# A change to a kernel

A Trainium2 kernel in Tile for eight cores. Each change is traced through the code before it is run; then its result is given, and at the end why.

## The inputs

From the reference program:

~~~python
kernel_name = 'mk_adj_preln_d2_adj_r2_ae166f'
~~~

The reference program's inputs, by name, type and shape, before any split over the cores:

~~~text
x: bfloat16 [1354, 512]
adj: bfloat16 [1354, 1354]
L0_gnn_W1: bfloat16 [512, 64]
L0_gnn_W2: bfloat16 [64, 64]
L0_gnn_W3: bfloat16 [512, 64]
L0_gnn_U1_0: bfloat16 [512, 512]
L0_gnn_U1_1: bfloat16 [512, 512]
L0_gnn_U2_0: bfloat16 [512, 512]
L0_gnn_U2_1: bfloat16 [512, 512]
L0_gnn_gamma: bfloat16 [512]
L0_gnn_beta: bfloat16 [512]
~~~

## The kernel

This version passes the check below.

~~~python
from contextlib import ExitStack
from collections import deque
from itertools import chain
import numpy as np
import concourse.bass as bass
import concourse.tile as tile
from concourse import mybir
from concourse.masks import make_identity
N = 1354
D = 512
DA = 64
C = 8
R = 170
S = 176
H = 88
H1 = R - H
NQ = C * S
KC = 11
L7 = N - 7 * R
NB = R - 128
BR = 3 * NB
BF = mybir.dt.bfloat16
F32 = mybir.dt.float32
I32 = mybir.dt.int32
ALU = mybir.AluOpType
ACT = mybir.ActivationFunctionType
AX = mybir.AxisListType
GROUPS = [list(range(8))]
P_TOP = 0.9
EPS = 1e-5
T_LO = 14490
NBIT = 11
HD = D // 2
PE_STEP = 1.35
ACT_STEP = 0.7
SIDE = 1.0 + 2.0**-10
UNIT = 1 << 16
def input_shard_spec():
    return {}
def kernel(tc, ins, outs):
    nc = tc.nc
    out = outs[0]
    x, adj = ins["x"], ins["adj"]
    W1, W2, W3 = ins["L0_gnn_W1"], ins["L0_gnn_W2"], ins["L0_gnn_W3"]
    U10, U11 = ins["L0_gnn_U1_0"], ins["L0_gnn_U1_1"]
    U20, U21 = ins["L0_gnn_U2_0"], ins["L0_gnn_U2_1"]
    gamma, beta = ins["L0_gnn_gamma"], ins["L0_gnn_beta"]
    pid = nc.sync.partition_id()
    why = "the index is below 8, so the rows stay inside the tensor"
    off = nc.s_assert_within(pid * R, min_val=0, max_val=7 * R, skip_runtime_bounds_check_because=why)
    off2 = nc.s_assert_within(
        pid * R + (L7 - ((pid + 1) // C) * (R - L7)), min_val=L7, max_val=N - (R - L7),
        skip_runtime_bounds_check_because=why,
    )
    row_ok = np.ones((C, 2, H), np.float32)
    row_ok[:, 1, H1:] = 0.0
    row_ok[7, 1, L7 - H :] = 0.0
    row_ok_t = nc.inline_tensor(row_ok.transpose(0, 2, 1).reshape(C * H, 2).copy(), name="row_ok")
    ET = mybir.EngineType
    with (
        tc.sbuf_pool(name="sb", bufs=1) as sb,
        tc.psum_pool(name="ps", bufs=1) as ps,
        tc.manual_schedule(engines={ET.PE, ET.Activation, ET.DVE, ET.Pool}),
    ):
        nc.scalar.preload_act_table_set("natural_log_exp_and_others")
        xm = sb.tile([H, 2, D], BF, name="xm")
        nc.gpsimd.memset(xm[64:H, 1, :], 0.0)
        def alloc_kt(nm):
            kt = sb.tile([DA + 1, NQ + 128], BF, name="kt" + nm)
            return kt, kt[0:DA, 0:NQ].rearrange("k (a r j) -> k a r j", a=2, r=C)
        def opened(dst, sems=1):
            stack = ExitStack()
            cc = stack.enter_context(tc.collective(replica_groups=GROUPS, shared_outs=[dst], sems=sems))
            return stack, cc
        kts = [alloc_kt("0"), alloc_kt("1")]
        kt_open = opened(kts[0][1])
        ident = sb.tile([128, 128], BF, name="ident")
        make_identity(nc, ident[:])
        identf = sb.tile([128, 128], F32, name="identf")
        make_identity(nc, identf[:])
        def own_rows(dst, src, width, eng):
            eng.dma_start(dst[:, 0, 0:width], src[bass.ds(off, H), :])
            eng.dma_start(dst[0 : L7 - H, 1, 0:width], src[bass.ds(off + H, L7 - H), :])
            eng.dma_start(dst[L7 - H : H1, 1, 0:width], src[bass.ds(off2, R - L7), :])
        own_rows(xm, x, D, nc.sync)
        w13 = sb.tile([128, 4, 128], BF, name="w13")
        nc.scalar.dma_start(w13[:, :, 0:DA], W3.rearrange("(c p) k -> p c k", p=128))
        nc.scalar.dma_start(w13[:, :, DA:128], W1.rearrange("(c p) k -> p c k", p=128))
        w2 = sb.tile([128, DA], BF, name="w2")
        nc.scalar.dma_start(w2[DA:128, :], W2[:, :])
        raw = sb.tile([H, 2, 8 * R], BF, name="raw")
        nc.gpsimd.memset(raw[:, :, N : 8 * R], 0.0)
        nc.gpsimd.memset(raw[64:H, 1, :], 0.0)
        own_rows(raw, adj, N, nc.sync)
        rok = sb.tile([H, 2], F32, name="rok")
        nc.sync.dma_start(rok[:], row_ok_t[bass.ds(pid * H, H), :])
        epst = sb.tile([128, 1], F32, name="epst")
        nc.vector.memset(epst[:], EPS)
        ones = sb.tile([128, 128], BF, name="ones")
        nc.vector.memset(ones[:], 1.0)
        onef = sb.tile([128, 1], F32, name="onef")
        nc.vector.memset(onef[:], 1.0)
        onesf = sb.tile([H, 128], F32, name="onesf")
        nc.gpsimd.memset(onesf[:], 1.0)
        def big(dt=F32):
            return ps.tile([128, 3, 512 if dt is F32 else 1024], dt, name="big", tag="big")
        def two():
            return ps.tile([128, 2, 512], F32, name="two", tag="two")
        def one(shape=(128, 512), dt=F32, tag="one", bufs=2):
            return ps.tile(list(shape), dt, name=tag, tag=tag, bufs=bufs)
        def tiny(shape):
            return one(shape, F32, "lb", 1)
        def rstd_of(rstd, mv):
            nc.scalar.activation(rstd, mv, ACT.Ln, bias=epst[0:H])
            nc.scalar.activation(rstd, rstd, ACT.Exp, scale=-0.5)
        def stats(mv, st, src):
            nc.vector.bn_stats(st, src)
            nc.vector.bn_aggr(mv, st)
        def aug(nm):
            kt = kts[int(nm)][0]
            nc.gpsimd.memset(kt[0:DA, NQ:], 0.0)
            nc.gpsimd.memset(kt[DA : DA + 1, 0:NQ], 0.0)
            v = kt[DA : DA + 1, 704:NQ].rearrange("p (r j) -> p r j", r=C)
            nc.gpsimd.memset(v[:, :, H1:H], -1e30)
            nc.gpsimd.memset(v[:, 7, L7 - H : H], -1e30)
            nc.gpsimd.memset(kt[DA : DA + 1, NQ:], -1e30)
            qt = sb.tile([DA + 1, S], BF, name="qt" + nm)
            nc.gpsimd.memset(qt[DA : DA + 1, :], 1.0)
            qb = sb.tile([DA + 1, 3, BR], BF, name="qb" + nm)
            nc.gpsimd.memset(qb[:], 0.0)
            for q in range(3):
                nc.gpsimd.memset(qb[DA : DA + 1, q, q * NB : (q + 1) * NB], 1.0)
            return kt, qt, qb
        att_in = [aug("0")]
        hg = sb.tile([H, 2, 640], BF, name="hg")
        hn = sb.tile([H, D], BF, name="hn")
        h = hg[:, :, 0:D]
        st0 = sb.tile([H, 2, 6], F32, name="st0")
        mv0 = sb.tile([H, 2, 2], F32, name="mv0")
        rstd0 = sb.tile([H, 2], F32, name="rstd0")
        nb0 = sb.tile([H, 1], F32, name="nb0")
        for a in range(2):
            stats(mv0[:, a, :], st0[:, a, :], xm[:, a, :])
        rstd_of(rstd0[:], mv0[:, :, 1])
        nc.vector.tensor_scalar(nb0[:], mv0[:, 1, 0:1], rstd0[:, 1:2], -1.0, op0=ALU.mult, op1=ALU.mult)
        nc.vector.tensor_scalar(
            hn[:], xm[:, 0, :], mv0[:, 0, 0:1], rstd0[:, 0:1], op0=ALU.subtract, op1=ALU.mult
        )
        nc.scalar.activation(hg[:, 1, 0:D], xm[:, 1, :], ACT.Relu, bias=nb0[:], scale=rstd0[:, 1:2])
        nc.vector.tensor_scalar_max(hg[:, 0, 0:D], hn[:], 0.0)
        def transpose_own(dst, src, engs):
            for c2 in range(2):
                pt = one((128, 2, 2, 128), BF)
                for a in range(2):
                    for cc in range(2):
                        c = c2 * 2 + cc
                        nc.tensor.transpose(
                            pt[:, cc, a, 0:H], src[:, a, c * 128 : (c + 1) * 128], ident[0:H, 0:H]
                        )
                engs[c2](
                    dst[:, c2 * 2 : c2 * 2 + 2, :].rearrange("p c (a i) -> p c a i", a=2),
                    pt[:, :, :, 0:H],
                )
        hT = sb.tile([128, 4, S], BF, name="hT")
        transpose_own(hT, hg, (nc.scalar.copy, nc.vector.tensor_copy))
        pq = one()
        for c in range(4):
            nc.tensor.matmul(pq[:, 0:S], w13[:, c, :], hT[:, c, :], start=c == 0, stop=c == 3)
        kq = sb.tile([128, S], BF, name="kq")
        nc.vector.tensor_copy(kq[0:DA, :], pq[0:DA, 0:S])
        def gather(dst, src, pat, **kw):
            with tc.collective(replica_groups=GROUPS, shared_outs=[dst], sems=1) as cc:
                (recv,) = cc.sems
                cc.remote_dma_broadcast_einops(dst, src, remote_sem=recv, **pat, **kw)
                cc.wait_inc(recv, 16, acquire=[dst])
        def gather_rows(dst, src):
            with tc.collective(replica_groups=GROUPS, shared_outs=[dst[:]], sems=2) as cc:
                for a in range(2):
                    da = dst[a * 64 : (a + 1) * 64]
                    cc.remote_dma_broadcast_einops(
                        da, src[:, a, :], remote_sem=cc.sems[a],
                        repeat="R (x c) f -> S (R x) c f", sizes={"c": KC},
                    )
                for a in range(2):
                    cc.wait_inc(cc.sems[a], 16, acquire=[dst[a * 64 : (a + 1) * 64]])
        def gather_kt(opened_, dst, src):
            stack, cc = opened_
            (recv,) = cc.sems
            cc.remote_dma_broadcast_einops(
                dst, src, remote_sem=recv, repeat="R k (a j) -> S k a R j", sizes={"a": 2}
            )
            cc.wait_inc(recv, 16, acquire=[dst])
            stack.close()
        gather_kt(kt_open, kts[0][1], kq[0:DA, :])
        nc.scalar.copy(kq[DA:128, :], pq[DA:128, 0:S])
        blk = sb.tile([128, 3, NB], F32, name="blk")
        for q in range(3):
            nc.vector.tensor_tensor(blk[:, q, :], identf[:, 0:NB], identf[:, NB : 2 * NB], ALU.add)
            nc.vector.tensor_tensor(blk[:, q, :], blk[:, q, :], identf[:, 2 * NB : BR], ALU.add)
        blk2 = blk[0:BR].rearrange("p a b -> p (a b)")
        def set_qb(qt, qb, eng):
            for q in range(3):
                eng(qb[0:DA, q, q * NB : (q + 1) * NB], qt[0:DA, 128:R])
        adjm = sb.tile([H, 2, NQ], BF, name="adjm")
        gap = adjm[:, :, 704:NQ].rearrange("p a (r j) -> p a r j", r=C)
        for a2 in range(2):
            nc.gpsimd.memset(gap[:, a2, :, H1:H], 0.0)
        for a2 in range(2):
            rv = raw[:, a2, :].rearrange("p (r i) -> p r i", r=C)
            for a, (j0, w) in enumerate(((0, H), (H, H1))):
                nc.vector.tensor_scalar(
                    adjm[:, a2, a * 704 : (a + 1) * 704].rearrange("p (r j) -> p r j", r=C)[:, :, 0:w],
                    rv[:, :, j0 : j0 + w], rok[:, a2 : a2 + 1], None, op0=ALU.mult,
                )
        rs = sb.tile([H, 2, 2], F32, name="rs")
        mT = sb.tile([128, KC, S], BF, name="mT")
        pq2 = one()
        nc.tensor.matmul(pq2[0:DA, 0:S], w2[DA:128, :], kq[DA:128, :], start=True, stop=True)
        nc.scalar.copy(att_in[0][1][0:DA, :], pq2[0:DA, 0:S])
        set_qb(att_in[0][1], att_in[0][2], nc.vector.tensor_copy)
        pn = one((128, 2, 128))
        for a in range(2):
            for c in range(4):
                nc.tensor.matmul(
                    pn[0:H, a, 0:DA], hT[:, c, a * H : (a + 1) * H], w13[:, c, 0:DA],
                    start=c == 0, stop=c == 3,
                )
            nc.tensor.matmul(
                pn[0:H, a, DA:128], kq[DA:128, a * H : (a + 1) * H], w2[DA:128, :],
                start=True, stop=True,
            )
        nc.scalar.copy(hg[:, :, D:640], pn[0:H, :, :])
        for a in range(2):
            nc.scalar.activation(
                mT[0:H].rearrange("p c i -> p (c i)")[:, 0:NQ], adjm[:, a, :], ACT.Copy,
                accum_out=rs[:, 0, a : a + 1],
            )
        adjc = sb.tile([128, KC, S], BF, name="adjc")
        with tc.collective(replica_groups=GROUPS, shared_outs=[adjc[:]], sems=4) as cc:
            for a2 in range(2):
                for a in range(2):
                    cc.remote_dma_broadcast_einops(
                        adjc[a2 * 64 : (a2 + 1) * 64, :, a * H : (a + 1) * H],
                        adjm[:, a2, a * 704 : (a + 1) * 704],
                        remote_sem=cc.sems[2 * a2 + a],
                        rearrange="R (x c) (S j) -> S (R x) c j", sizes={"c": KC},
                    )
            for a2 in range(2):
                for a in range(2):
                    cc.wait_inc(
                        cc.sems[2 * a2 + a], 16,
                        acquire=[adjc[a2 * 64 : (a2 + 1) * 64, :, a * H : (a + 1) * H]],
                    )
        HG = sb.tile([128, KC, 640], BF, name="HG", tag="HG")
        gather_rows(HG, hg)
        u10, u11, u20, u21 = [
            sb.tile([128, 4, D], BF, name=nm) for nm in ("u10", "u11", "u20", "u21")
        ]
        gam = sb.tile([H, D], BF, name="gam")
        bet = sb.tile([H, D], BF, name="bet")
        def load_late():
            for t, u in ((u10, U10), (u11, U11), (u21, U21), (u20, U20)):
                nc.scalar.dma_start(t[:], u.rearrange("(c p) k -> p c k", p=128))
            nc.scalar.dma_start(gam[:], gamma[:].partition_broadcast(H))
            nc.scalar.dma_start(bet[:], beta[:].partition_broadcast(H))
        adjT = sb.tile([128, KC, S], BF, name="adjT")
        s2 = sb.tile([128, KC, S], BF, name="s2")
        SF = sb.tile([128, KC, 2, C, H], BF, name="SF")
        SFv = SF[:].rearrange("p c a r (x b) -> p c (a r x) b", x=8)
        def adjacency():
            for c4 in range(0, KC, 4):
                n = min(4, KC - c4)
                item, pt = yield from hold("one", lambda: one((128, 4, 256), BF))
                for q in range(n):
                    for a in range(2):
                        nc.tensor.transpose(
                            pt[:, q, a * H : (a + 1) * H], adjm[:, a, c4 + q : NQ : KC], ident[0:H, 0:H]
                        )
                later(item, 0.65, lambda c4=c4, n=n, pt=pt: nc.scalar.copy(
                    adjT[:, c4 : c4 + n, :], pt[:, 0:n, 0:S]
                ))
                yield 0.35
            yield from until(item)
        def gather_sf():
            with tc.collective(replica_groups=GROUPS, shared_outs=[SF[:]], sems=2) as cc:
                for a in range(2):
                    cc.remote_dma_broadcast_einops(
                        SF[:, :, a], s2[:, :, a * H : (a + 1) * H], remote_sem=cc.sems[a],
                        repeat="R p c i -> S p c R i",
                    )
                for a in range(2):
                    cc.wait_inc(cc.sems[a], 16, acquire=[SF[:, :, a]])
        att_in.append(aug("1"))
        evq = deque()
        closing = []
        spare = [None]
        def warm(n):
            for _ in range(n):
                nc.tensor.matmul(spare[0][:, 0, :], ident[:], HG[:, 0, 0:512], start=True, stop=True)
        rings = {"one": (2, []), "two": (1, []), "spare": (1, [])}
        def hold(tag, alloc):
            n, ring = rings[tag]
            while (len(ring) >= n and not ring[-n][0]) or (closing and tag == "one"):
                yield None
            item = [False, 0.0, None]
            ring.append(item)
            return item, alloc()
        def later(item, cost, fn):
            item[1], item[2] = cost, fn
            evq.append(item)
        def until(item):
            while not item[0]:
                yield None
        def evacuate(budget):
            while evq and budget > 0.0:
                item = evq.popleft()
                budget -= item[1]
                item[2]()
                item[0] = True
        step = [0]
        def from_step(k):
            while step[0] < k:
                yield None
        def settle():
            evacuate(1e9)
        ea = sb.tile([128, NQ], BF, name="ea")
        fa = sb.tile([128, NQ], BF, name="fa")
        eb = sb.tile([BR, 512], BF, name="eb")
        fb = sb.tile([BR, 512], BF, name="fb")
        eT = sb.tile([128, KC, S], BF, name="eT")
        nc.gpsimd.memset(eT[:, :, R:S], 1.0)
        tT = sb.tile([128, S], BF, name="tT")
        nc.gpsimd.memset(tT[:, R:S], 1.0)
        def keep_warm(rhs, n):
            if n <= 0:
                return
            pw = big()[:, 0, :]
            for _ in range(n):
                nc.tensor.matmul(pw, ident[0 : rhs.shape[0], :], rhs, start=True, stop=True)
        def e_transposed():
            for c0 in (0, 6):
                n = min(6, KC - c0)
                item, pt = yield from hold("one", lambda: one((128, 1024), BF))
                for c in range(c0, c0 + n):
                    nc.tensor.transpose(
                        pt[:, (c - c0) * 128 : (c - c0 + 1) * 128], ea[:, c:NQ:KC], ident[:]
                    )
                later(item, 0.7, lambda c0=c0, n=n, pt=pt: nc.scalar.copy(
                    eT[:, c0 : c0 + n, 0:128], pt[:, 0 : n * 128].rearrange("p (c f) -> p c f", c=n)
                ))
                yield 0.4
            item, pt = yield from hold("one", lambda: one((128, 4, 128), BF))
            for cl in range(4):
                nc.tensor.transpose(
                    pt[:, cl, 0:BR], eb[:, cl * 128 : (cl + 1) * 128], ident[0:BR, 0:BR]
                )
            def copies():
                nc.scalar.copy(
                    eT[:, 0:8, 128:R].rearrange("p (s c) r -> p c s r", s=2),
                    pt[:, :, 0 : 2 * NB].rearrange("p c (s r) -> p c s r", s=2),
                )
                nc.scalar.copy(eT[:, 8:11, 128:R], pt[:, 0:3, 2 * NB : BR])
            later(item, 0.7, copies)
            yield 0.25
        fs = sb.tile([128, NQ], BF, name="fs")
        def attention(idx, works, mid=None):
            kt, qt, qb = att_in[idx]
            nm = str(idx)
            cth = sb.tile([128, 2], F32, name="cth" + nm)
            nth = sb.tile([128, 1], F32, name="nth" + nm)
            w0 = sb.tile([128, 1], F32, name="w0" + nm)
            cnt = sb.tile([128, 1], F32, name="cnt" + nm)
            half = 1 << 7
            t2 = sb.tile([128, 3], I32, name="t2" + nm)
            tm = sb.tile([128, 3], I32, name="tm" + nm)
            t_first = T_LO + (1 << (NBIT - 1))
            nc.vector.memset(t2[:, 0:1], (t_first - half) * UNIT)
            nc.vector.memset(t2[:, 1:3], t_first * UNIT)
            thf, taf, tbf = [t2[:, i : i + 1].bitcast(F32) for i in range(3)]
            mass = sb.tile([128, 2], F32, name="mass" + nm)
            g2 = sb.tile([128, 3], F32, name="g2" + nm)
            nc.vector.memset(g2[:], 0.0)
            la = big()
            for g, (c0, w) in enumerate(((0, 512), (512, 512), (1024, 384))):
                nc.tensor.matmul(la[:, g, 0:w], qt[:, 0:128], kt[:, c0 : c0 + w], start=True, stop=True)
            lb = one((128, 512), F32, "lb", 1)
            for q in range(3):
                for cl in range(4):
                    c = 4 * q + cl
                    col = kt[:, c:NQ:KC] if c < KC else kt[:, NQ : NQ + 128]
                    nc.tensor.matmul(
                        lb[0:BR, cl * 128 : (cl + 1) * 128], qb[:, q, :], col,
                        start=q == 0 and cl == 0, stop=q == 2, skip_group_check=True,
                    )
            late = mid() if mid else None
            laf = la[:].rearrange("p g f -> p (g f)")[:, 0:NQ]
            m = sb.tile([128, 8], F32, name="m" + nm)
            for g, w in enumerate((512, 512, 384)):
                nc.vector.reduce_max(m[:, 4 + g : 5 + g], la[:, g, 0:w], axis=AX.X)
            nc.vector.reduce_max(m[:, 0:1], m[:, 4:7], axis=AX.X)
            nc.vector.tensor_scalar(m[:, 1:2], m[:, 0:1], -1.0, None, op0=ALU.mult)
            z = sb.tile([128, 2], F32, name="z" + nm)
            nc.scalar.activation(ea[:], laf, ACT.Exp, bias=m[:, 1:2], accum_out=z[:, 0:1])
            nc.vector.reduce_max(m[0:BR, 2:3], lb[0:BR, :], axis=AX.X)
            if late:
                late()
            pm = one()
            nc.tensor.transpose(pm[0:1, 0:BR], m[0:BR, 2:3], identf[0:BR, 0:BR])
            mrow = sb.tile([1, 3, NB], F32, name="mrow" + nm)
            nc.vector.reduce_max(
                mrow[:, 0, :], pm[0:1, 0:BR].rearrange("p (s r) -> p r s", s=3), axis=AX.X
            )
            if idx:
                for _ in range(3):
                    nc.tensor.matmul(pm[:, 128:512], ident[:], HG[:, 0, 0:384], start=True, stop=True)
            nc.vector.tensor_copy(mrow[:, 1:3, :], mrow[:, 0:1, :].broadcast_to([1, 2, NB]))
            pm2 = one()
            nc.tensor.matmul(
                pm2[0:BR, 0:1], mrow[:].rearrange("p a b -> p (a b)"), onef[0:1, :], start=True, stop=True
            )
            nc.scalar.mul(m[0:BR, 3:4], pm2[0:BR, 0:1], -1.0)
            if idx:
                for _ in range(4):
                    nc.tensor.matmul(pm2[:, 128:512], ident[:], HG[:, 0, 0:384], start=True, stop=True)
            nc.scalar.activation(
                eb[:], lb[0:BR, :], ACT.Exp, bias=m[0:BR, 3:4], accum_out=z[0:BR, 1:2]
            )
            def scan_a():
                nc.vector.scalar_tensor_tensor(
                    fa[:], ea[:], taf, ea[:], op0=ALU.is_ge, op1=ALU.mult, accum_out=mass[:, 0:1]
                )
            def scan_b():
                nc.vector.scalar_tensor_tensor(
                    fb[:], eb[:], tbf[0:BR], eb[:], op0=ALU.is_ge, op1=ALU.mult,
                    accum_out=mass[0:BR, 1:2],
                )
            def max_a():
                nc.vector.tensor_scalar(
                    fa[:], ea[:], taf, w0[:], op0=ALU.max, op1=ALU.add, accum_out=mass[:, 0:1]
                )
            def sign_a():
                nc.scalar.activation(fs[:], ea[:], ACT.Sign, bias=taf, scale=-SIDE, accum_out=cnt[:])
            main, fill = works
            spare[0] = big()
            closing.clear()
            for k in range(NBIT):
                s = 1 << (NBIT - 1 - k)
                step[0] = idx * NBIT + k
                if k == 0:
                    scan_a()
                    nc.vector.tensor_scalar(cth[:, 0:1], z[:, 0:1], P_TOP, None, op0=ALU.mult)
                    nc.vector.tensor_scalar(nth[:], z[:, 0:1], -P_TOP, None, op0=ALU.mult)
                    pz = tiny((128, 1))
                    nc.tensor.matmul(pz[0:BR], blk2, z[0:BR, 1:2], start=True, stop=True)
                    scan_b()
                    nc.vector.tensor_scalar(cth[0:BR, 1:2], pz[0:BR], P_TOP, None, op0=ALU.mult)
                else:
                    sign_a()
                    nc.vector.scalar_tensor_tensor(
                        w0[:], taf, -NQ / 2.0, nth[:], op0=ALU.mult, op1=ALU.add
                    )
                    scan_b()
                    nc.vector.tensor_scalar(
                        tm[:], t2[:], float(((s >> 1) - s) * UNIT), None, op0=ALU.add
                    )
                    max_a()
                    evacuate(ACT_STEP)
                pb = tiny((128, 1))
                nc.tensor.matmul(pb[0:BR], blk2, mass[0:BR, 1:2], start=True, stop=True)
                if k == 0:
                    nc.vector.tensor_scalar(
                        tm[:], t2[:], float(((s >> 1) - s) * UNIT), None, op0=ALU.add
                    )
                nc.vector.tensor_scalar(g2[0:BR, 2:3], pb[0:BR], cth[0:BR, 1:2], None, op0=ALU.is_ge)
                if k == 0:
                    nc.vector.tensor_scalar(
                        g2[:, 0:2], mass[:, 0:1].broadcast_to([128, 2]), cth[:, 0:1], None, op0=ALU.is_ge
                    )
                else:
                    nc.vector.scalar_tensor_tensor(
                        g2[:, 0:2], cnt[:].broadcast_to([128, 2]), thf,
                        mass[:, 0:1].broadcast_to([128, 2]), op0=ALU.mult, op1=ALU.is_le,
                    )
                nc.vector.scalar_tensor_tensor(
                    t2[:], g2[:], float(s * UNIT), tm[:], op0=ALU.mult, op1=ALU.add
                )
                if k == 0 and idx == 0:
                    load_late()
                if k == NBIT - 3:
                    closing.append(k)
                spent, cols = 0.0, 0
                while k < NBIT - 1 and spent < PE_STEP:
                    w = next(main, None)
                    if w is None:
                        w = next(fill, None)
                    if w is None:
                        break
                    spent += w
                    cols += int(w / 0.43 * 1024)
                n_idle = max(0, -(-(2300 - cols) // 512))
                warm(min(n_idle, (1, 2, 5)[k] if k < 3 and idx == 0 else 2 * k + 2))
            settle()
            closing.clear()
            if idx:
                for w in main:
                    if w is None:
                        settle()
                settle()
            dga = sb.tile([128, 128], BF, name="dga" + nm)
            dgb = sb.tile([NB, NB], BF, name="dgb" + nm)
            nc.vector.tensor_scalar(dga[:], ident[:], taf, None, op0=ALU.mult)
            pT = one()
            nc.tensor.matmul(pT[:, 0:128], ones[:], dga[:], start=True, stop=True)
            nc.vector.tensor_scalar(dgb[:], ident[0:NB, 0:NB], tbf[0:NB], None, op0=ALU.mult)
            nc.tensor.matmul(pT[:, 128:R], ones[0:NB, :], dgb[:], start=True, stop=True)
            nc.vector.tensor_copy(tT[:, 0:R], pT[:, 0:R])
            keep_warm(HG[:, 0, 0:512], 4)
        def masked(each):
            def ge(c0, n):
                nc.vector.tensor_tensor(
                    mT[:, c0 : c0 + n, :], eT[:, c0 : c0 + n, :],
                    tT[:].unsqueeze(1).broadcast_to([128, n, S]), ALU.is_ge,
                )
            def mul(eng, c0, n):
                eng.tensor_tensor(
                    mT[:, c0 : c0 + n, :], mT[:, c0 : c0 + n, :], eT[:, c0 : c0 + n, :], ALU.mult
                )
            ge(0, 3)
            ge(8, 3)
            mul(nc.gpsimd, 8, 3)
            mul(nc.vector, 0, 3)
            each(0, 3)
            ge(3, 3)
            ge(6, 2)
            mul(nc.vector, 3, 3)
            each(3, 3)
            mul(nc.vector, 6, 2)
            each(8, 3)
            each(6, 2)
        def rowmm(dst, lt, rhs, extra):
            for c in range(KC):
                for a in range(2):
                    nc.tensor.matmul(
                        dst[0:H, a, :], lt[:, c, a * H : (a + 1) * H], rhs(c), start=c == 0, stop=False
                    )
                yield 0.43
            for a in range(2):
                nc.tensor.matmul(dst[0:H, a, :], ident[0:H, 0:H], extra[:, a, :], start=False, stop=True)
            yield 0.43
        def proj(dst, lts, start=True, stop=True):
            n = 4 * len(lts)
            i = 0
            for lt, u in lts:
                for c in range(4):
                    for a in range(2):
                        nc.tensor.matmul(
                            dst[0:H, a, :], lt[:, c, a * H : (a + 1) * H], u[:, c, :],
                            start=start and i == 0, stop=stop and i == n - 1,
                        )
                    i += 1
                    yield 0.43
        dr = sb.tile([H, 2], F32, name="dr")
        deg = sb.tile([H, 2], F32, name="deg")
        pos = sb.tile([H, 2], F32, name="pos")
        dinv = sb.tile([H, 2], F32, name="dinv")
        DI = sb.tile([128, KC, 1], F32, name="DI")
        xk = sb.tile([128, KC, S], BF, name="xk")
        ident2 = sb.tile([128, 128], BF, name="ident2")
        xf = sb.tile([H, 2, D], BF, name="xf")
        xfT = sb.tile([128, 4, S], BF, name="xfT")
        c1 = sb.tile([H, 2, D], BF, name="c1")
        C1 = sb.tile([128, KC, D], BF, name="C1", tag="C1")
        PT = sb.tile([128, KC, S], BF, name="PT")
        xb = sb.tile([H, 2, D], F32, name="xb")
        xaT = sb.tile([128, 4, S], BF, name="xaT")
        v1 = sb.tile([H, 2, D], BF, name="v1")
        V1 = sb.tile([128, KC, D], BF, name="V1")
        rb = sb.tile([H, 2, D], BF, name="rb")
        base = sb.tile([H, 2, D], BF, name="base")
        tail = []
        def pprime(cjs):
            for i0 in range(0, len(cjs), 2):
                js = cjs[i0 : i0 + 2]
                n = len(js)
                if tail:
                    if tail[0] % 3 == 1:
                        tail.append(big())
                    pp, item = tail[-1][:, (tail[0] - 1) % 3, :], [False, 0.0, None]
                    tail[0] += 1
                else:
                    item, pp = yield from hold("one", one)
                for q, cj in enumerate(js):
                    for ck in range(KC):
                        nc.tensor.matmul(
                            pp[:, q * S : (q + 1) * S], SFv[:, ck, :, cj], xk[:, ck, :],
                            start=ck == 0, stop=False,
                        )
                        if ck == 5:
                            yield 0.45
                    nc.tensor.matmul(
                        pp[:, q * S : (q + 1) * S], ident2[:], xk[:, cj, :], start=False, stop=True
                    )
                    if q == n - 1:
                        later(item, 0.45, lambda js=js, n=n, pp=pp: nc.scalar.activation(
                            PT[:, js[0] : js[0] + n, :],
                            pp[:, 0 : n * S].rearrange("p (c i) -> p c i", c=n), ACT.Copy, scale=0.5,
                        ))
                    yield 0.45
        rdr = sb.tile([128, S], F32, name="rdr")
        ddr = sb.tile([H, 2, H], F32, name="ddr")
        def work0():
            yield from adjacency()
            nc.gpsimd.tensor_scalar(dr[:], rs[:, 0, :], 1.0, 1e-12, op0=ALU.add, op1=ALU.max)
            nc.vector.reciprocal(dr[:], dr[:])
            for a in range(2):
                nc.gpsimd.tensor_scalar(
                    ddr[:, a, :], identf[0:H, 0:H], dr[:, a : a + 1], 1.0, op0=ALU.mult, op1=ALU.mult
                )
            yield from from_step(3)
            item, prs = yield from hold("one", one)
            for a in range(2):
                nc.tensor.matmul(
                    prs[:, S + a * H : S + (a + 1) * H], onesf[0:H, :], ddr[:, a, :], start=True, stop=True
                )
            for c in range(KC):
                nc.tensor.matmul(prs[:, 0:S], ones[:], adjc[:, c, :], start=c == 0, stop=c == KC - 1)
            junk = sb.tile([H, H], F32, name="junk")
            def degrees():
                nc.scalar.copy(rdr[:], prs[:, S : 2 * S])
                for a in range(2):
                    nc.vector.scalar_tensor_tensor(
                        junk[:], prs[0:H, a * H : (a + 1) * H], 1.0, ident[0:H, 0:H],
                        op0=ALU.mult, op1=ALU.mult, accum_out=rs[:, 1, a : a + 1],
                    )
                nc.gpsimd.tensor_tensor(deg[:], rs[:, 0, :], rs[:, 1, :], ALU.add)
                nc.gpsimd.tensor_scalar(deg[:], deg[:], 0.5, 1.0, op0=ALU.mult, op1=ALU.add)
                nc.gpsimd.tensor_scalar(pos[:], deg[:], 0.0, 1.0, op0=ALU.is_gt, op1=ALU.mult)
                nc.gpsimd.tensor_scalar(deg[:], deg[:], 1e-18, 1.0, op0=ALU.max, op1=ALU.mult)
                nc.gpsimd.tensor_scalar(ident2[:], ident[:], 2.0, 1.0, op0=ALU.mult, op1=ALU.mult)
                nc.gpsimd.tensor_tensor(s2[:], adjT[:], adjc[:], ALU.add)
            def inverse_root():
                nc.scalar.activation(dinv[:], deg[:], ACT.Ln)
                nc.scalar.activation(dinv[:], dinv[:], ACT.Exp, scale=-0.5)
                nc.gpsimd.tensor_tensor(dinv[:], dinv[:], pos[:], ALU.mult)
            later(item, 0.7, degrees)
            root = [False, 0.7, inverse_root]
            evq.append(root)
            yield 0.9
            it2, pr = yield from hold("two", two)
            for c in range(KC):
                for d in range(4):
                    nc.tensor.matmul(
                        pr[:, d // 2, (d % 2) * S : (d % 2 + 1) * S], HG[:, c, d * 128 : (d + 1) * 128],
                        adjT[:, c, :], start=c == 0 and d % 2 == 0, stop=False, skip_group_check=True,
                    )
                yield 0.3
            for d in range(4):
                for a in range(2):
                    o0 = (d % 2) * S + a * H
                    nc.tensor.matmul(
                        pr[:, d // 2, o0 : o0 + H], h[:, a, d * 128 : (d + 1) * 128], ident[0:H, 0:H],
                        start=False, stop=a == 1, skip_group_check=True,
                    )
            def xf_out(b):
                nc.vector.tensor_tensor(
                    xfT[:, 2 * b : 2 * b + 2, :], pr[:, b, 0 : 2 * S].rearrange("p (c i) -> p c i", c=2),
                    rdr[:].unsqueeze(1).broadcast_to([128, 2, S]), ALU.mult,
                )
            evq.append([False, 0.4, lambda: xf_out(0)])
            later(it2, 0.4, lambda: xf_out(1))
            yield 0.3
            yield from until(root)
            gather_rows(DI, dinv[:].unsqueeze(2))
            nc.gpsimd.tensor_tensor(xk[:], adjT[:], DI[:].broadcast_to([128, KC, S]), ALU.mult)
            it3, _ = yield from hold("spare", lambda: None)
            pc = spare[0][:, 1:3, :]
            pj = proj(pc, [(hT, u10), (xfT, u11)])
            for _ in range(4):
                yield next(pj)
            yield from until(it2)
            yield from pj
            evq.append([False, 0.5, lambda: nc.scalar.copy(c1[:, 0, :], pc[0:H, 0, :])])
            later(it3, 0.5, lambda: nc.scalar.copy(c1[:, 1, :], pc[0:H, 1, :]))
            yield from until(it3)
            gather_rows(C1, c1)
            for a in range(2):
                nc.gpsimd.tensor_tensor(xb[:, a, :], xm[:, a, :], bet[:], ALU.add)
        pgen = chain(from_step(NBIT + 4), pprime(list(range(KC))))
        rest = work0()
        attention(0, (rest, chain(e_transposed(), pgen)))
        kt1_open = opened(kts[1][1])
        RB = sb.tile([128, S], F32, name="RB")
        pk = one()
        pr_ = one()
        def k1_part(c0, n):
            for c in range(c0, c0 + n):
                nc.tensor.matmul(pr_[:, 0:S], ones[:], mT[:, c, :], start=c == 0, stop=c == 7)
                nc.tensor.matmul(
                    pk[:, 0:S], HG[:, c, D:640], mT[:, c, :], start=c == 0, stop=c == 7
                )
        masked(k1_part)
        nc.scalar.activation(RB[:], pr_[:, 0:S], ACT.Ln)
        nc.scalar.activation(RB[:], RB[:], ACT.Exp, scale=-1.0)
        k1 = sb.tile([DA, S], BF, name="k1")
        nc.vector.tensor_tensor(k1[:], pk[0:DA, 0:S], RB[0:DA, :], ALU.mult)
        gather_kt(kt1_open, kts[1][1], k1[:])
        nc.vector.tensor_tensor(att_in[1][1][0:DA, :], pk[DA:128, 0:S], RB[DA:128, :], ALU.mult)
        set_qb(att_in[1][1], att_in[1][2], nc.vector.tensor_copy)
        def xa_part(d):
            px = one()
            for c in range(KC):
                nc.tensor.matmul(
                    px[:, 0:S], HG[:, c, d * 128 : (d + 1) * 128], mT[:, c, :],
                    start=c == 0, stop=c == KC - 1,
                )
            return lambda: nc.vector.tensor_tensor(xaT[:, d, :], px[:, 0:S], RB[:], ALU.mult)
        for d in range(3):
            xa_part(d)()
        def work1():
            gather_sf()
            item, pv = yield from hold("two", two)
            yield from proj(pv, [(xaT, u21)])
            evq.append([False, 0.5, lambda: nc.scalar.copy(v1[:, 0, :], pv[0:H, 0, :])])
            later(item, 0.5, lambda: nc.scalar.copy(v1[:, 1, :], pv[0:H, 1, :]))
            it2, _ = yield from hold("spare", lambda: None)
            pr2 = spare[0][:, 1:3, :]
            yield from rowmm(pr2, adjT, lambda c: C1[:, c, :], c1)
            evq.append([False, 0.5, lambda: nc.scalar.activation(
                rb[:, 0, :], pr2[0:H, 0, :], ACT.Copy, scale=dr[:, 0:1]
            )])
            later(it2, 0.5, lambda: nc.scalar.activation(
                rb[:, 1, :], pr2[0:H, 1, :], ACT.Copy, scale=dr[:, 1:2]
            ))
            yield from until(item)
            gather_rows(V1, v1)
            yield from until(it2)
            item, pz0 = yield from hold("two", two)
            for a in range(2):
                nc.tensor.matmul(pz0[0:H, a, :], ident[0:H, 0:H], h[:, a, :], start=True, stop=False)
            yield 0.45
            yield from proj(pz0, [(xaT, u20)], False, False)
            for a in range(2):
                nc.tensor.matmul(pz0[0:H, a, :], ident[0:H, 0:H], rb[:, a, :], start=False, stop=True)
            yield 0.45
            evq.append([False, 0.5, lambda: nc.scalar.copy(base[:, 0, :], pz0[0:H, 0, :])])
            later(item, 0.5, lambda: nc.scalar.copy(base[:, 1, :], pz0[0:H, 1, :]))
            yield from until(item)
        attention(1, (chain(rest, work1()), chain(e_transposed(), pgen)), lambda: xa_part(3))
        G2 = sb.tile([128, KC, D], BF, name="G2", tag="C1")
        g_stack, g_cc = opened(G2[:], 3)
        pz1 = two()
        prw = one()
        def z_half(a, c):
            for hd in range(2):
                f = slice(hd * HD, (hd + 1) * HD)
                nc.tensor.matmul(
                    pz1[0:H, a, f], mT[:, c, a * H : (a + 1) * H], V1[:, c, f],
                    start=c == 0 and hd == 0, stop=False, skip_group_check=True,
                )
        Z_ORDER = (0, 1, 2, 3, 4, 5, 8, 9, 10, 6, 7)
        def row_sums(a, cs):
            for c in cs:
                nc.tensor.matmul(
                    prw[:, a * H : (a + 1) * H], ones[:], mT[:, c, a * H : (a + 1) * H],
                    start=c == 0, stop=c == 7,
                )
        def z_part(c0, n):
            row_sums(0, range(c0, c0 + n))
            for c in range(c0, c0 + n):
                z_half(0, c)
        masked(z_part)
        dsum = sb.tile([H, 2, H], BF, name="dsum")
        rsum = sb.tile([H, 2, 2], F32, name="rsum")
        y0 = sb.tile([H, 2, D], F32, name="y0")
        x1 = sb.tile([H, 2, D], F32, name="x1")
        g2 = sb.tile([H, 2, D], BF, name="g2")
        st = sb.tile([H, 4, 6], F32, name="st")
        mv = sb.tile([H, 4, 2], F32, name="mv")
        rstd = sb.tile([H, 4], F32, name="rstd")
        sc = sb.tile([H, 2, 2], F32, name="sc")
        def norm_rows(a):
            nc.vector.scalar_tensor_tensor(
                dsum[:, a, :], prw[0:H, a * H : (a + 1) * H], 1.0, ident[0:H, 0:H],
                op0=ALU.mult, op1=ALU.mult, accum_out=rsum[:, a, 0:1],
            )
            nc.vector.tensor_scalar(
                rsum[:, a, 1:2], rsum[:, a, 0:1], rsum[:, a, 0:1], EPS, op0=ALU.mult, op1=ALU.mult
            )
            nc.tensor.matmul(
                pz1[0:H, a, :], dsum[:, a, :], base[:, a, :], start=False, stop=True, skip_group_check=True
            )
        def ln_in(a):
            stats(mv[:, a, :], st[:, a, :], pz1[0:H, a, :])
            nc.scalar.activation(rstd[:, a : a + 1], mv[:, a, 1:2], ACT.Ln, bias=rsum[:, a, 1:2])
            nc.scalar.activation(rstd[:, a : a + 1], rstd[:, a : a + 1], ACT.Exp, scale=-0.5)
            nc.vector.scalar_tensor_tensor(
                y0[:, a, :], pz1[0:H, a, :], mv[:, a, 0:1], gam[:], op0=ALU.subtract, op1=ALU.mult
            )
        def ln_out(a):
            nc.vector.scalar_tensor_tensor(
                x1[:, a, :], y0[:, a, :], rstd[:, a : a + 1], xb[:, a, :], op0=ALU.mult, op1=ALU.add
            )
            stats(mv[:, 2 + a, :], st[:, 2 + a, :], x1[:, a, :])
            rstd_of(rstd[:, 2 + a : 3 + a], mv[:, 2 + a, 1:2])
        def scales(a):
            nc.vector.tensor_tensor(sc[:, a, 0:1], rstd[:, 2 + a : 3 + a], dinv[:, a : a + 1], ALU.mult)
            nc.vector.tensor_scalar(
                sc[:, a, 1:2], mv[:, 2 + a, 0:1], sc[:, a, 0:1], -1.0, op0=ALU.mult, op1=ALU.mult
            )
        def send(i, a, f0, f1):
            g_cc.remote_dma_broadcast_einops(
                G2[a * 64 : (a + 1) * 64, :, f0:f1], g2[:, a, f0:f1], remote_sem=g_cc.sems[i],
                repeat="R (x c) f -> S (R x) c f", sizes={"c": KC},
            )
        norm_rows(0)
        ln_in(0)
        row_sums(1, Z_ORDER)
        for c in Z_ORDER:
            z_half(1, c)
        norm_rows(1)
        tail.append(1)
        def p_pairs(n):
            got = len(evq) + n
            while len(evq) < got and next(pgen, False) is not False:
                pass
        p_pairs(3)
        ln_out(0)
        ln_in(1)
        scales(0)
        nc.scalar.activation(g2[:, 0, :], x1[:, 0, :], ACT.Relu, bias=sc[:, 0, 1:2], scale=sc[:, 0, 0:1])
        evacuate(0.1)
        ln_out(1)
        scales(1)
        nc.scalar.activation(
            g2[:, 1, 0:HD], x1[:, 1, 0:HD], ACT.Relu, bias=sc[:, 1, 1:2], scale=sc[:, 1, 0:1]
        )
        nc.vector.tensor_scalar(
            hn[:, HD:D], x1[:, 1, HD:D], sc[:, 1, 0:1], sc[:, 1, 1:2], op0=ALU.mult, op1=ALU.add
        )
        nc.vector.tensor_scalar_max(g2[:, 1, HD:D], hn[:, HD:D], 0.0)
        send(0, 0, 0, D)
        send(1, 1, 0, HD)
        send(2, 1, HD, D)
        g_cc.wait_inc(g_cc.sems[0], 16, acquire=[G2[0:64]])
        g_cc.wait_inc(g_cc.sems[1], 16, acquire=[G2[64:128, :, 0:HD]])
        g_cc.wait_inc(g_cc.sems[2], 16, acquire=[G2[64:128, :, HD:D]])
        g_stack.close()
        settle()
        while next(pgen, False) is not False:
            settle()
        settle()
        keep_warm(g2[:, 1, :], 4)
        o = sb.tile([H, 2, 2, HD], BF, name="o")
        O = sb.tile([H, 2, 2, C, HD], BF, name="O", tag="HG")
        o_stack, o_cc = opened(O[:], 4)
        pieces = [(hd, a) for hd in range(2) for a in range(2)]
        def piece(i):
            hd, a = pieces[i]
            py = one()
            for c in range(KC):
                nc.tensor.matmul(
                    py[0:H, 0:HD], PT[:, c, a * H : (a + 1) * H], G2[:, c, hd * HD : (hd + 1) * HD],
                    start=c == 0, stop=c == KC - 1,
                )
            nc.vector.tensor_tensor(
                o[:, hd, a, :], py[0:H, 0:HD], x1[:, a, hd * HD : (hd + 1) * HD], ALU.add
            )
            o_cc.remote_dma_broadcast_einops(
                O[:, hd, a], o[:, hd, a, :], remote_sem=o_cc.sems[i], repeat="R p f -> S p R f"
            )
        def landed(i):
            hd, a = pieces[i]
            o_cc.wait_inc(o_cc.sems[i], 16, acquire=[O[:, hd, a]])
            w, w7 = ((H, H), (H1, L7 - H))[a]
            f = slice(hd * HD, (hd + 1) * HD)
            nc.sync.dma_start(
                out[0 : 7 * R, f].rearrange("(r i) d -> i r d", r=7)[a * H : a * H + w],
                O[0:w, hd, a, 0:7, :],
            )
            nc.scalar.dma_start(out[7 * R + a * H : 7 * R + a * H + w7, f], O[0:w7, hd, a, 7, :])
        piece(0)
        piece(1)
        landed(0)
        piece(2)
        landed(1)
        piece(3)
        landed(2)
        landed(3)
        o_stack.close()
~~~

## The check

Each version is built for the chip and then run in the instruction-level simulator with its race detector on. The run must end, and the outputs must be finite and agree with the reference within bounds. A version can fail by a data race, a semaphore race, a deadlock, NaN or inf, wrong values, a read of memory that it has not written, or a refusal by the build. The simulator fills memory that was never written with NaN and refuses most reads of bytes that still belong to an earlier tile. Tile gives a tile its slot at its first write; tiles of one tag take their slots in the order in which the code first writes them, while other ready work may be reordered; a deadlock over slots is found when the kernel is built.

## Change 1, to the kernel above

~~~diff
--- before.py
+++ after.py
@@ -32,7 +32,7 @@
 NBIT = 11
 HD = D // 2
 PE_STEP = 1.35
-ACT_STEP = 0.7
+ACT_STEP = 1.0
 SIDE = 1.0 + 2.0**-10
 UNIT = 1 << 16
 def input_shard_spec():
@@ -291,6 +291,9 @@
                 for a in range(2):
                     cc.wait_inc(cc.sems[a], 16, acquire=[SF[:, :, a]])
         att_in.append(aug("1"))
+        dr = sb.tile([H, 2], F32, name="dr")
+        rdr = sb.tile([128, S], F32, name="rdr")
+        ddr = sb.tile([H, 2, H], F32, name="ddr")
         evq = deque()
         closing = []
         spare = [None]
@@ -312,7 +315,9 @@
             while not item[0]:
                 yield None
         def evacuate(budget):
-            while evq and budget > 0.0:
+            first = True
+            while evq and (first or evq[0][1] <= budget):
+                first = False
                 item = evq.popleft()
                 budget -= item[1]
                 item[2]()
@@ -441,6 +446,7 @@
             def sign_a():
                 nc.scalar.activation(fs[:], ea[:], ACT.Sign, bias=taf, scale=-SIDE, accum_out=cnt[:])
             main, fill = works
+            et = e_transposed()
             spare[0] = big()
             closing.clear()
             for k in range(NBIT):
@@ -452,6 +458,13 @@
                     nc.vector.tensor_scalar(nth[:], z[:, 0:1], -P_TOP, None, op0=ALU.mult)
                     pz = tiny((128, 1))
                     nc.tensor.matmul(pz[0:BR], blk2, z[0:BR, 1:2], start=True, stop=True)
+                    if idx == 0:
+                        nc.vector.tensor_scalar(dr[:], rs[:, 0, :], 1.0, 1e-12, op0=ALU.add, op1=ALU.max)
+                        nc.vector.reciprocal(dr[:], dr[:])
+                        for a in range(2):
+                            nc.vector.tensor_scalar(
+                                ddr[:, a, :], identf[0:H, 0:H], dr[:, a : a + 1], None, op0=ALU.mult
+                            )
                     scan_b()
                     nc.vector.tensor_scalar(cth[0:BR, 1:2], pz[0:BR], P_TOP, None, op0=ALU.mult)
                 else:
@@ -489,6 +502,10 @@
                 if k == NBIT - 3:
                     closing.append(k)
                 spent, cols = 0.0, 0
+                if k > 0:
+                    w = next(et, None) or 0.0
+                    spent += w
+                    cols += int(w / 0.43 * 1024)
                 while k < NBIT - 1 and spent < PE_STEP:
                     w = next(main, None)
                     if w is None:
@@ -497,10 +514,12 @@
                         break
                     spent += w
                     cols += int(w / 0.43 * 1024)
-                n_idle = max(0, -(-(2300 - cols) // 512))
+                n_idle = max(0, -(-(2600 - cols) // 512))
                 warm(min(n_idle, (1, 2, 5)[k] if k < 3 and idx == 0 else 2 * k + 2))
             settle()
             closing.clear()
+            for w in et:
+                settle()
             if idx:
                 for w in main:
                     if w is None:
@@ -559,7 +578,6 @@
                         )
                     i += 1
                     yield 0.43
-        dr = sb.tile([H, 2], F32, name="dr")
         deg = sb.tile([H, 2], F32, name="deg")
         pos = sb.tile([H, 2], F32, name="pos")
         dinv = sb.tile([H, 2], F32, name="dinv")
@@ -606,16 +624,8 @@
                             pp[:, 0 : n * S].rearrange("p (c i) -> p c i", c=n), ACT.Copy, scale=0.5,
                         ))
                     yield 0.45
-        rdr = sb.tile([128, S], F32, name="rdr")
-        ddr = sb.tile([H, 2, H], F32, name="ddr")
         def work0():
             yield from adjacency()
-            nc.gpsimd.tensor_scalar(dr[:], rs[:, 0, :], 1.0, 1e-12, op0=ALU.add, op1=ALU.max)
-            nc.vector.reciprocal(dr[:], dr[:])
-            for a in range(2):
-                nc.gpsimd.tensor_scalar(
-                    ddr[:, a, :], identf[0:H, 0:H], dr[:, a : a + 1], 1.0, op0=ALU.mult, op1=ALU.mult
-                )
             yield from from_step(3)
             item, prs = yield from hold("one", one)
             for a in range(2):
@@ -687,7 +697,7 @@
                 nc.gpsimd.tensor_tensor(xb[:, a, :], xm[:, a, :], bet[:], ALU.add)
         pgen = chain(from_step(NBIT + 4), pprime(list(range(KC))))
         rest = work0()
-        attention(0, (rest, chain(e_transposed(), pgen)))
+        attention(0, (rest, pgen))
         kt1_open = opened(kts[1][1])
         RB = sb.tile([128, S], F32, name="RB")
         pk = one()
@@ -745,7 +755,7 @@
             evq.append([False, 0.5, lambda: nc.scalar.copy(base[:, 0, :], pz0[0:H, 0, :])])
             later(item, 0.5, lambda: nc.scalar.copy(base[:, 1, :], pz0[0:H, 1, :]))
             yield from until(item)
-        attention(1, (chain(rest, work1()), chain(e_transposed(), pgen)), lambda: xa_part(3))
+        attention(1, (chain(rest, work1()), pgen), lambda: xa_part(3))
         G2 = sb.tile([128, KC, D], BF, name="G2", tag="C1")
         g_stack, g_cc = opened(G2[:], 3)
         pz1 = two()
~~~

### Trace

**1. The hunks, in order.**
- `ACT_STEP` goes from 0.7 to 1.0. It is the evacuation budget per search step.
- `dr`, `rdr` and `ddr` are created earlier, with the same shapes and names.
- `evacuate` takes one queue item always, and a further one only if its cost fits the remaining budget.
- `attention` makes its own `et = e_transposed()`.
- At k == 0 of attention 0, `dr` and `ddr` are computed on VectorE.
- For k > 0, `et` is advanced once per step, ahead of `main`. It uses tag "one".
- The warm-up constant goes from 2300 to 2600. These matmuls write bank 0 of `spare[0]`, tag "big".
- `for w in et: settle()` is added after the search.
- The old definitions and the GpSimd `dr`/`ddr` block leave `work0`.
- Both `attention` calls pass `pgen` alone as fill.

**2. The moved `dr`/`ddr`.** Are the bytes written first? `rs[:, 0, a]` comes from the `accum_out` of the ACT Copy loop, before attention 0. `identf` is built at the top. The new VectorE instructions take SBUF operands starting at partition 0, and each uses an immediate or one [88,1] fp32 scalar. `dr` and `ddr` are whole before the `prs` matmuls read `ddr`. The chain add, reciprocal, multiply is a same-engine read-after-write, which the Trainium skill says needs a semaphore; all three go through tiles in plain code, whose accesses Tile tracks. `degrees` still writes `rdr` before `xf_out` reads it. Space is unchanged. This closes.

**3. Does `et` read finished data?** It first runs at k = 1. `ea` and `eb` come from the Exp activations before the loop, and the scans write only `fa`, `fb` and `fs`. That closes too.

**4. Slots.** The default is `bufs=1`. "big" holds three banks in one slot, "two" holds two banks, "one" has two single banks and "lb" one: 3 + 2 + 2 + 1 = 8. PSUM is full, with one slot for "big". Successive "big" tiles in attention 0 are `la`, then `spare[0] = big()`, then `pw = big()[:, 0, :]` inside `keep_warm`. So, with PE scheduled manually, every matmul into the spare tile has to be written before `keep_warm`. `work0` takes `pc = spare[0][:, 1:3, :]`. Does it still finish with `pc` inside attention 0?

**5. The old pacing, for comparison.** The old `evacuate(0.7)` ran while budget > 0, so 0.65 + 0.65 both passed.
- k=0: A0, A1 (adjacency). k=1: both are copied; A2 and E0 are written. k=2: A2 and E0 are copied; E1 and E2 are written.
- k=3: E1 is copied; `prs` and two `pr` trips. k=4: five trips. k=5: the rest of `pr`.
- k=6: root is done, the DI gather, four `proj` steps. k=7: both `xf_out`, the other four `proj` steps.
- k=8: the `c1` copies are queued. k=9: they run, and `work0` ends.

It ended on the last step in which `main` is pulled, since the pull loop needs `k < NBIT - 1`. There was no slack.

**6. The new pacing, by hand.** `hold("one")` needs `ring[-2]` done. In attention 0 `pgen` gives only None, because it waits for step 15.
- k=0: A0 (0.35), A1 (0.70). The third adjacency hold sees A0 not done and yields None.
- k=1: `evacuate(1.0)` takes A0, leaving 0.35; A1 costs 0.65 and stays. `et` sees A0 done and writes E0. `main` sees A1 not done: None.
- k=2: A1 is copied; E0 (0.7) does not fit 0.35. `et` writes E1. `main` sees E0 not done: None.
- k=3: E0 is copied, E1 stays. `et` writes E2. `main` sees E1 not done: None.
- k=4: E1 is copied. `et` is exhausted. `main` writes A2, then waits in `until(item)`.
- k=5: E2 is copied, leaving 0.3; A2 (0.65) stays. `main` still waits.
- k=6: A2 is copied. `prs` (0.9) and `pr` trips c = 0, 1: 1.5 spent.
- k=7: `degrees` runs, leaving 0.3; `root` (0.7) stays. Trips c = 2..6.
- k=8: `root` runs. Trips c = 7..10, then the identity matmuls: 1.5.
- k=9: `xf_out(0)` and `xf_out(1)` both run (0.4, then 0.4 out of 0.6). `main` passes `until(root)`, does the DI gather and `xk`, takes "spare", and makes four `proj` steps: 0.43, 0.86, 1.29, 1.72. The loop stops.
- k=10: `main` is not pulled.

**7. The state left behind.** `proj(pc, [(hT, u10), (xfT, u11)])` has issued c = 0..3 of `u10`. The four `u11` chunks, with the `stop`, and the two `scalar.copy` reads of `pc` are still unwritten. Does anything finish them here? `settle()` empties `evq` only, which does not hold them. `for w in et: settle()` finds `et` finished. `if idx:` skips the drain of `main` for idx 0. The generator `rest` is resumed only in attention 1, through `chain(rest, work1())`, and `pc` was bound to attention 0's spare tile, so the new `spare[0]` does not replace it.

**8. What follows.** Attention 0 next writes `keep_warm(HG[:, 0, 0:512], 4)`. Its matmul is the first write of a new "big" tile, and the one slot belongs to the old spare tile until that tile's last accessor. That accessor (the `u11` matmuls, then the `c1` copies) comes later in the program. PE is in `manual_schedule(engines={ET.PE, ...})`, so the `keep_warm` matmul stays ahead of the `u11` matmuls. It waits for a release that depends on instructions behind it on its own queue. `la = big()` in attention 1 stands behind it as well.

**9. The remaining places.** `for w in et` in attention 1 and an open `pgen` pair are reached only after this point. The FIFO order of `evq` is kept, so no copy overtakes another.

**10. Weighing.** The pacing is computed in Python at build time, so the half-open `pc` occurs on every schedule. The moved arithmetic is sound. The forecast is a slot cycle on tag "big", between `keep_warm` and the rest of `proj(pc, ...)`, found when the kernel is built.

Verdict before the run: it deadlocks (chance of passing: 4 in 100).

### Result

The version deadlocked.

~~~text
concourse.bass_interp.DeadlockException: Deadlock detected!
Tile big_653 (needed by I-654, InstMatmult from kernel.py::344) is waiting for a slot of tag 'big' (without tag= or offset=, a tile's tag is its name) of pool 'ps' (bufs=1); all of that tag's slots are held by big_347.
If the tiles on a line above must be live at the same time, raise bufs= for their tag or give some of them another tag.
Core 0, ins I-655, InstMatmult from kernel.py::344 deadlocked waiting for instruction I-654, InstMatmult from kernel.py::344 to start in instruction I-655
Core 0, ins I-656, InstMatmult from kernel.py::344 deadlocked waiting for instruction I-655, InstMatmult from kernel.py::344 to start in instruction I-656
Core 0, ins I-667, InstMatmult from kernel.py::707 deadlocked waiting for instruction I-657, InstMatmult from kernel.py::344 to start in instruction I-667
Core 0, ins I-668, InstMatmult from kernel.py::708 deadlocked waiting for instruction I-667, InstMatmult from kernel.py::707 to start in instruction I-668
Core 0, ins I-669, InstMatmult from kernel.py::707 deadlocked waiting for instruction I-667, InstMatmult from kernel.py::707 to start in instruction I-669
Core 0, ins I-669, InstMatmult from kernel.py::707 deadlocked waiting for instruction I-668, InstMatmult from kernel.py::708 to start in instruction I-669
Core 0, ins I-670, InstMatmult from kernel.py::708 deadlocked waiting for instruction I-668, InstMatmult from kernel.py::708 to start in instruction I-670
Core 0, ins I-670, InstMatmult from kernel.py::708 deadlocked waiting for instruction I-667, InstMatmult from kernel.py::707 to start in instruction I-670
Core 0, ins I-670, InstMatmult from kernel.py::708 deadlocked waiting for instruction I-669, InstMatmult from kernels/tile_own_2
~~~

## Trying a fix

Steps 7 and 8 found it: I-654, the first `keep_warm` matmul, needs big_653, while big_347, attention 0's spare tile, stays held by the unwritten end of `proj(pc, ...)`. The repair must finish `main` before `keep_warm`; the `if idx:` around that drain is the line to lift.

~~~diff
--- before.py
+++ after.py
@@ -521,9 +521,8 @@
             for w in et:
                 settle()
-            if idx:
-                for w in main:
-                    if w is None:
-                        settle()
-                settle()
+            for w in main:
+                if w is None:
+                    settle()
+            settle()
             dga = sb.tile([128, 128], BF, name="dga" + nm)
             dgb = sb.tile([NB, NB], BF, name="dgb" + nm)
~~~

In attention 0 the drain writes the `u11` matmuls, both `c1` copies and the `C1` gather before `keep_warm`; every `until` is met by `settle()`. No tile is added. In attention 1, counted by hand, `e_transposed` ends at k=4, `main` at k=8, and two `pprime` pairs are complete before `closing` blocks a third, so no pair stays open. A miscount there is the remaining risk, and a small one. Chance of passing: 91 in 100.

The patched version passed the check.

The run confirms that draining `main` before `keep_warm` cures the fault; the patched version was not run on a chip. The try's "must finish `main` before `keep_warm`" asks for more than the slot needs: only the `u11` matmuls and the two `c1` copies touch the spare tile, and the `C1` gather could be written later as far as tag `big` goes. The hand counts for attention 1 are not tested one by one, nor is any hunk of change 1 alone. Given up is the overlap of the second half of `proj(pc, ...)`, the `c1` copies and the `C1` gather with search steps: in attention 0 they are now written after the search.

## Why change 1 failed

The deciding rule is the message's: a new tile of a tag waits while all the slots of that tag are held, and `big` has one. With PE scheduled manually, work that would free the slot cannot overtake the matmul that waits for it. `if idx:` also stands in the earlier passing kernel; there `work0` ended at k=9, by step 5's count, so nothing was left over for a drain to finish.

On a chip. The build stops while the instructions are being ordered, so no program exists and nothing reaches a chip.

The trace in hindsight. The forecast was right. Step 7 decided it, with step 6's counts, which hold on recount, as do step 5's. Three false phrases do no harm. Step 1's "The old definitions and the GpSimd `dr`/`ddr` block leave `work0`" holds for the block alone, since the definitions of `dr`, `rdr` and `ddr` stood outside `work0`. Step 3's "the scans write only `fa`, `fb` and `fs`" leaves out `mass` and `cnt`, written through `accum_out`; `ea` and `eb` are still untouched. Step 2's "each uses an immediate or one [88,1] fp32 scalar" does not fit `nc.vector.reciprocal`, which takes neither. The first build stopped before it could test step 2's moved arithmetic, but the patched version keeps it and passes. The trace named no second fault, and the run of the patched version showed none.

To carry over. When a change alters the pacing of generators that use a single-slot tile, count by hand whether each finishes with that tile before the next tile of the tag is written, and look for a drain that a condition skips.
